# A change to a kernel

A Trainium2 kernel in raw Bass. Each change is traced through the code before it is run; then its result is given, and at the end why.

## The inputs

From the reference program:

~~~python
kernel_name = 'mk_decoder_preln_d4_seqx_r4_e8c41b'
~~~

The reference program's inputs, by name, type and shape:

~~~text
x: float32 [2, 1024, 256]
ctx_1024: float32 [2, 77, 256]
mask_BxS2_bk0: bool [2, 77]
mask_Bx1xSxS2_if1: int32 [2, 1, 1024, 77]
L0_attn_rms_scale: float32 [256]
L0_attn_split_scale: float32 [256]
L0_attn_W_K: float32 [256, 512]
L0_attn_W_ugg: float32 [256, 1536]
L0_attn_W_out: float32 [512, 256]
L0_xattn_g1: float32 [256]
L0_xattn_b1: float32 [256]
L0_xattn_g2: float32 [256]
L0_xattn_b2: float32 [256]
L0_xattn_Wq: float32 [256, 1024]
L0_xattn_Wkv: float32 [256, 2048]
L0_xattn_Wout: float32 [1024, 256]
L0_ffn_w1_w: float32 [1024, 256]
L0_ffn_w1_s: float32 [1024]
L0_ffn_w2_w: float32 [1024, 256]
L0_ffn_w2_s: float32 [1024]
L0_ffn_h1_w: float32 [1024, 1024]
L0_ffn_h1_s: float32 [1024]
L0_ffn_h2_w: float32 [1024, 1024]
L0_ffn_h2_s: float32 [1024]
L0_ffn_w3_w: float32 [256, 1024]
L0_ffn_w3_s: float32 [256]
L1_attn_w_qkv: float32 [256, 768]
L1_attn_w_out: float32 [512, 256]
L1_attn_alpha: float32 [16]
L1_attn_beta: float32 [16]
L1_xattn_fm_w: float32 [16, 16]
L1_xattn_fm_b: float32 [16]
L1_xattn_fc_w: float32 [256, 512]
L1_xattn_fc_b: float32 [256]
L1_ffn_gamma: float32 [256]
L1_ffn_beta: float32 [256]
L1_ffn_router_w: float32 [8, 256]
L1_ffn_W1: float32 [8, 256, 1024]
L1_ffn_W2: float32 [8, 1024, 256]
L2_attn_Wqkv: float32 [768, 256]
L2_attn_bqkv: float32 [768]
L2_attn_Wout: float32 [256, 256]
L2_attn_bout: float32 [256]
L2_attn_gamma: float32 [256]
L2_attn_beta: float32 [256]
L2_xattn_Wv: float32 [16, 16]
L2_xattn_Wk: float32 [16, 16]
L2_xattn_Wq: float32 [16, 16]
L2_xattn_Wo: float32 [256, 256]
L2_xattn_bo: float32 [256]
L2_ffn_weight: float32 [256, 256]
L2_ffn_gate_w: float32 [8, 256]
L2_ffn_lora_U: float32 [8, 16, 256]
L2_ffn_lora_V: float32 [8, 256, 16]
L3_attn_W_DQ: float32 [128, 16]
L3_attn_W_UQ: float32 [16, 128]
L3_attn_W_DKV: float32 [256, 16]
L3_attn_W_UKV: float32 [32, 256]
L3_attn_W_QR: float32 [64, 16]
L3_attn_W_KR: float32 [64, 16]
L3_attn_W_O: float32 [16, 16]
L3_attn_q_norm_w: float32 [16]
L3_attn_k_norm_w: float32 [16]
L3_xattn_Wq: float32 [256, 256]
L3_xattn_bq: float32 [256]
L3_xattn_Wk: float32 [256, 256]
L3_xattn_bk: float32 [256]
L3_xattn_Wv: float32 [256, 256]
L3_xattn_bv: float32 [256]
L3_xattn_Wo: float32 [256, 256]
L3_xattn_bo: float32 [256]
L3_ffn_weight: float32 [256, 256]
~~~

## The kernel

This version passes the check below. Parts that the changes do not touch are left out, as marked.

~~~python
import numpy as np
from contextlib import ExitStack
import concourse.bass as bass
from concourse import mybir
F32 = mybir.dt.float32
F32R = mybir.dt.float32r
ALU = mybir.AluOpType
ACT = mybir.ActivationFunctionType
AXX = mybir.AxisListType.X
ds = bass.ds
P = 128
B, S, D = 2, 1024, 256
NT = B * S // P
CH = 512
TC = CH // P
NC = B * S // CH
KD = D // P
# ... lines 18 to 20 left out
class Event:
    def __init__(self, nc, name):
        self.sem = nc.alloc_semaphore(name)
# ... lines 24 to 27 left out
    def at(self, it, k):
        return self.sem, self.base + it * self.per + k
    def end(self, iters=1):
        self.base += self.per * iters
class Banks:
    def __init__(self, g, fills):
        self.g = g
        self.bank, self.nth, self.per = {}, {}, [0] * 8
# ... lines 36 to 39 left out
    def free(self, name, it):
        b = self.bank[name]
        return self.g.bank_free[b], self.g.fills[b] + it * self.per[b] + self.nth[name]
    def full(self, name, it):
        b = self.bank[name]
        return self.g.bank_full[b], self.g.fills[b] + it * self.per[b] + self.nth[name] + 1
    def read(self, name, it):
        sem, n = self.free(name, it)
        return sem, n + 1
    def fill(self, name):
        return self.g.bank_full[self.bank[name]]
    def release(self, name):
        return self.g.bank_free[self.bank[name]]
    def end(self, iters=1):
        for b in range(8):
            self.g.fills[b] += self.per[b] * iters
class Chain:
    def __init__(self, eng, event, it):
        self.eng, self.event, self.it, self.n = eng, event, it, 0
    def __call__(self, ins):
        self.later(ins)
        self.wait(self.n)
    def later(self, ins):
        self.n += 1
        ins.then_inc(self.event.sem, 1)
    def wait(self, n):
        self.eng.wait_ge(*self.event.at(self.it, n))
    def close(self):
        assert self.n == self.event.per, (self.n, self.event.per)
class Kernel:
    def __init__(self, nc, ctx):
        self.nc = nc
        self.ctx = ctx
        self.events = {}
        self.names = {}
        self.fills = [1] * 8
# ... lines 76 to 78 left out
        self.ident = self.sb(ctx, "ident", [P, P])
# ... lines 80 to 82 left out
        self.mean = self.sb(ctx, "mean", [P, NT])
        self.rstd = self.sb(ctx, "rstd", [P, NT])
        self.std = self.sb(ctx, "std", [P, NT])
        self.bt = self.sb(ctx, "bt", [P, 3, NT])
# ... lines 87 to 89 left out
    def sb(self, ctx, name, shape, dt=F32):
        self.names[name] = n = self.names.get(name, 0) + 1
        return ctx.enter_context(self.nc.sbuf_tensor(name if n == 1 else f"{name}_{n}", shape, dt))
    def ev(self, name, per=1):
        e = self.events.get(name)
        if e is None:
            e = self.events[name] = Event(self.nc, name)
        e.begin(per)
        return e
    def bk(self, b):
        return self.ps[:, b, :]
def rows(w):
    return w.rearrange("(k p) n -> p k n", p=P)
def col(v):
    return v.rearrange("(k p) -> p k", p=P)
def load(eng, dst, src, event):
    eng.dma_start(dst, src).then_inc(event.sem, 16)
def opening(g, x):
# ... lines 108 to 112 left out
    with nc.Block() as block:
# ... lines 114 to 128 left out
        def _(pool):
            pool.memset(g.ident[:], 0.0).then_inc(zeroed.sem, 1)
# ... lines 131 to 136 left out
def ln_stats_vector(g, dve, src, n, spread, rooted, link):
    for t in range(n):
        ins = dve.bn_stats(g.bn[:, t, :], src[:, t, :])
    ins.then_inc(g.ev_bn.sem, 1)
    dve.wait_ge(*g.ev_bn.at(0, 1))
    bt = g.bt[:, :, 0:n]
# ... lines 143 to 151 left out
LN_LINKS = 3
def ln_stats_scalar(g, act, n, spread, rooted):
    act.wait_ge(*spread.at(0, 1))
    act.activation(g.std[:, 0:n], g.bt[:, 1, 0:n], ACT.Sqrt, scale=1.0 / D, bias=g.eps[:, 0:1])\
        .then_inc(rooted.sem, 1)
def ln_block(g, loads=None):
    nc = g.nc
    g.ev_bn = g.ev("bn_stats_done", 1)
    spread, rooted, step = g.ev("ln_variance", 1), g.ev("ln_root", 1), g.ev("ln_step", LN_LINKS)
# ... lines 161 to 175 left out
def normalise(g, dve, c, z4):
    for j in range(TC):
        t = ds(c * TC + j, 1)
        ins = dve.tensor_scalar(z4[:, j, :], g.x[:, t, :].rearrange("p a b -> p (a b)"), g.mean[:, t], g.rstd[:, t],
                                ALU.subtract, ALU.mult)
    return ins
def turn(g, pe, bk, it, names, src4):
    for k, name in enumerate(names):
        pe.wait_ge(*bk.free(name, it))
        for j in range(TC):
            ins = pe.transpose(g.ps[:, bk.bank[name], j * P:(j + 1) * P], src4[:, j, k * P:(k + 1) * P], g.ident[:])
        ins.then_inc(bk.fill(name), 1)
def twice_normalised(g, add, loads=None):
    nc = g.nc
    ln_block(g, loads)
    with nc.Block() as block:
        @block.vector
        def _(dve):
            for t in range(NT):
                dve.tensor_scalar(g.z[:, t, :], g.x[:, t, :], g.mean[:, t:t + 1], g.rstd[:, t:t + 1], ALU.subtract, ALU.mult)
    g.ev_bn = g.ev("bn_stats_done", 1)
    spread, rooted, step = g.ev("ln_variance", 1), g.ev("ln_root", 1), g.ev("ln_step", LN_LINKS)
    with nc.Block() as block:
        @block.vector
        def _(dve):
            link = Chain(dve, step, 0)
            ln_stats_vector(g, dve, g.z, NT, spread, rooted, link)
            link.close()
        @block.gpsimd
        def _(pool):
            if add:
                with pool.Fori(0, NC) as c:
                    t = ds(c * TC, TC)
                    pool.tensor_tensor(g.x[:, t, :], g.x[:, t, :], g.z[:, t, :], ALU.add)
        @block.scalar
        def _(act):
            ln_stats_scalar(g, act, NT, spread, rooted)
    for e in (g.ev_bn, spread, rooted, step):
        e.end()
# ... lines 215 to 250 stand in the diff
                sp.wait_ge(*cleared.at(0, 16))
            @block.gpsimd
# ... lines 253 to 352 stand in the diff
    PAIRS, G4 = 8, 4
    LP = L2 + 1
    NK = S // P
    TOK, NLN = B * S, NT + B
    SC = float(np.float32(1.0) / np.sqrt(np.sqrt(HD)).astype(np.float32))
    def lo(t):
        return t.bitcast(F32)
    with ExitStack() as ctx:
        sb = lambda n, s, dt=F32: g.sb(ctx, n, s, dt)
        zH, zL = sb("zH", [P, KD, TOK + B * LP], F32R), sb("zL", [P, KD, TOK + B * LP], F32R)
        wH, wL = sb("wH", [P, G4, 3, KD, 2 * P], F32R), sb("wL", [P, G4, 3, KD, 2 * P], F32R)
        wo = sb("wo", [P, PAIRS, D])
        mrow, mcol = sb("mrow", [P, B * L2]), sb("mcol", [L2, B])
        WQ, WK, WV = range(3)
        weights_in = [g.ev(f"weights{grp}_loaded", 64) for grp in range(G4)]
        with ExitStack() as inner:
            sb = lambda n, s, dt=F32: g.sb(inner, n, s, dt)
            ws = sb("ws", [P, G4, 3, KD, 2 * P])
            z, cx, zf = sb("z_all", [P, NLN, D]), sb("cx", [P, B, D]), sb("zf", [P, KD, TOK + B * LP])
            cols = sb("cols", [P, 4, KD])
            mrow_int, mcol_int = sb("mrow_int", [P, B * L2], mybir.dt.int32), sb("mcol_int", [L2, B], mybir.dt.int32)
            bn, bt, mean, rstd, std, both = (sb(n, [P, *w]) for n, w in (("bn18", (NLN, 6)), ("bt18", (3, NLN)), ("mean18", (NLN,)),
                                                                        ("rstd18", (NLN,)), ("std18", (NLN,)), ("both18", (NLN,))))
            CUT = [(c * CH, CH) for c in range(NC)] + [(TOK, B * LP)]
            bk = Banks(g, [(f"t{k}_{c}", 2 * (c % 2) + k) for c in range(NC + 1) for k in range(KD)])
            small_in, cx_in, zeroed = g.ev("w_loaded", 16 * 6), g.ev("ctx_loaded", 16), g.ev("ctx_zeroed", 1)
            stats, spread, rooted, step = g.ev("bn_stats_done", 1), g.ev("ln_variance", 2), g.ev("ln_root", 2), g.ev("ln_step", 6)
            z_made, zH_made = g.ev("z_made", NC + 1), g.ev("zH_made", KD * (NC + 1))
            wH_made = g.ev("wH_made", G4)
            with nc.Block() as block:
                @block.sync
                def _(sp):
                    sp.wait_ge(*zeroed.at(0, 1))
                    load(sp, cx[0:L2, :, :], ctx_rows.rearrange("b l d -> l b d"), cx_in)
                    for i, v in enumerate((g1, b1, g2, b2)):
# ... lines 388 to 402 left out
                def _(dve):
# ... lines 404 to 426 left out
                    dve.tensor_tensor(bt[:, 1, :], bt[:, 1, :], rstd[:], ALU.mult).then_inc(spread.sem, 1)
# ... lines 428 to 442 left out
                    dve.wait_ge(*small_in.at(0, 96))
# ... lines 444 to 464 left out
                def _(act):
                    for i in range(2):
                        act.wait_ge(*spread.at(0, i + 1))
                        act.activation(std[:], bt[:, 1, :], ACT.Sqrt, scale=1.0 / D, bias=g.eps[:, 0:1]).then_inc(rooted.sem, 1)
                    act.wait_ge(*small_in.at(0, 96))
                    for c, (c0, w) in enumerate(CUT):
                        at = 2 if c < NC else 0
                        for k in range(KD):
                            act.wait_ge(*bk.full(f"t{k}_{c}", 0))
                            act.activation(zf[:, k, c0:c0 + w], g.bk(bk.bank[f"t{k}_{c}"])[:, 0:w], ACT.Identity, scale=cols[:, at, k:k + 1],
                                           bias=cols[:, at + 1, k:k + 1]).then_inc(bk.release(f"t{k}_{c}"), 1)
                    for grp in range(G4):
                        act.wait_ge(*weights_in[grp].at(0, 64))
                        act.activation(wH[:, grp], ws[:, grp], ACT.Copy).then_inc(wH_made.sem, 1)
# ... lines 479 to 481 left out
        sb = lambda n, s, dt=F32: g.sb(ctx, n, s, dt)
# ... lines 483 to 488 left out
        RING = 4
# ... lines 490 to 492 left out
        Q, GROUPS = 2 * U, U // 2
# ... lines 494 to 527 left out
        fills = [(misc[o], 6 + i % 2) for i, o in enumerate(others)]
        fills += [(f"s{n}_{a}", (2 * n + a) % 3) for n in range(Q * NT9) for a in range(HN)] + [(f"o{q}", 3) for q in range(Q)]
        fills += [(f"m{q}_{i}_{a}", 4 + a) for q, i in items for a in range(HN)]
        bk = Banks(g, fills)
# ... lines 532 to 542 left out
        pv, added = g.ev("pv_done", Q * NK), g.ev("sums_added", Q * NK * HN)
        masked, step = g.ev("ctx_masked", Q), g.ev("dve_step", 2 * Q)
        inverted, scaled = g.ev("inverted", Q), g.ev("heads_scaled", Q)
        with nc.Block() as block:
            @block.gpsimd
            def _(pool):
                pool.memset(nm[:], 0.0).then_inc(zeroed.sem, 1)
                for n in range(Q * NT9):
# ... lines 551 to 553 left out
                    for a in range(HN):
                        now, r = acc[:, q % 2, a, :], keys_of(t)
                        pool.wait_ge(*bk.read(f"s{n}_{a}", 0))
                        if t == 1:
                            if q >= 2:
                                pool.wait_ge(*bk.full(misc["sums", q - 2, 0], 0))
                            pool.tensor_tensor(now, pf[:, (n - 1) % RING, a, :], pf[:, n % RING, a, :], ALU.add).then_inc(added.sem, 1)
                        else:
                            pool.wait_ge(*added.at(0, summed_after(n - 1) - HN + a + 1))
                            pool.tensor_tensor(now[0:r, :], now[0:r, :], pf[0:r, n % RING, a, :], ALU.add).then_inc(added.sem, 1)
            @block.tensor
            def _(pe):
                SIDE = (slice(0, HD), slice(HD, P))
                def scores(n):
                    q, t = divmod(n, NT9)
                    u, cc = divmod(q, 2)
                    if t == 0:
                        pe.wait_ge(*bk.read(misc["turn", q, 0], 0))
# ... lines 572 to 611 left out
                def other(kind, x, i):
# ... lines 613 to 615 left out
                    if kind == "sums":
                        pe.wait_ge(*added.at(0, HN * NK * (x + 1)))
# ... lines 618 to 672 left out
            def _(act):
                def probabilities(n):
                    q, t = divmod(n, NT9)
                    r = keys_of(t)
                    if n >= RING:
                        act.wait_ge(*used(n - RING))
                        act.wait_ge(*added.at(0, summed_after(n - RING + 1 if (n - RING) % NT9 == 0 else n - RING)))
                    for a in range(HN):
                        act.wait_ge(*bk.full(f"s{n}_{a}", 0))
                        bias = mcol[:, q // (2 * PAIRS):q // (2 * PAIRS) + 1] if t == NK else 0.0
                        act.activation(pf[0:r, n % RING, a, :], g.bk(bk.bank[f"s{n}_{a}"])[0:r, :], ACT.Exp, bias=bias)\
                            .then_inc(bk.release(f"s{n}_{a}"), 1)
                def heads_out(q):
# ... lines 686 to 688 left out
                    act.activation(oraw[:, q % 2, :], g.bk(3), ACT.Copy).then_inc(bk.release(f"o{q}"), 1)
                def other(kind, x, i):
# ... lines 691 to 695 left out
                    if kind == "sums":
                        if x:
                            act.wait_ge(*inverted.at(0, x))
                        act.activation(sums[:], src, ACT.Copy).then_inc(bk.release(name), 1)
                    elif kind == "turn":
                        act.activation(mrows[:, x % 2, :], src, ACT.Copy).then_inc(bk.release(name), 1)
# ... lines 702 to 706 left out
                    else:
                        c0, w = KCOLS[i]
                        act.activation((kH if kind == "k" else qH)[:, x % 2, c0:c0 + w], src[:, 0:w], ACT.Copy, scale=SC).then_inc(hi_made.sem, 1)
                one = g.eps[:, 2:3]
                act.activation(ones_r[:], one.broadcast_to([P, P]), ACT.Copy).then_inc(ones_made.sem, 1)
                act.activation(ones_f[:], one.broadcast_to([P, HD]), ACT.Copy).then_inc(ones_made.sem, 1)
# ... lines 713 to 727 left out
            def _(dve):
# ... lines 729 to 754 left out
                def other(kind, x, i):
                    name = misc[kind, x, i]
                    src = g.bk(bk.bank[name])
                    if kind in "kq":
                        c0, w = KCOLS[i]
                        hi, low = (kH, kL) if kind == "k" else (qH, qL)
# ... lines 761 to 764 left out
                    elif kind == "y":
# ... lines 766 to 768 left out
                        xt = g.x[:, t:t + 2, :]
# ... lines 770 to 778 left out
                def scale(q):
# ... lines 780 to 820 left out
def stage_l0_ffn(g, w1, s1, w2, s2, h1, hs1, h2, hs2, w3, s3):
    nc = g.nc
    H = 1024
    HB = H // P
    HALVES, HC = B, NC // B
    HT = HC * TC
    PASSES = ((0, 0), (1, 0), (0, 1))
    RING, GR, RAW = 3, 3, 2
    lo = lambda t: t.bitcast(F32)
    with ExitStack() as ctx:
        sb = lambda n, s, dt=F32: g.sb(ctx, n, s, dt)
        ga = [sb(f"ga_{n}", [P, HB, HC * CH], F32R) for n in ("hi", "lo")]
        gb = [sb(f"gb_{n}", [P, HB, HC * CH], F32R) for n in ("hi", "lo")]
        zT = [t[:, 0:KD, :] for t in gb]
        raw = sb("w_raw", [P, RAW, HB * P])
        ws = [sb(f"w_{n}", [P, RING, HB * P], F32R) for n in ("hi", "lo")]
        w3s = [sb(f"w3_{n}", [P, HB, D], F32R) for n in ("hi", "lo")]
        gf = sb("gf", [P, GR, CH])
        c1, c2, c3, c4, r3 = sb("c1", [P, HB]), sb("c2", [P, HB]), sb("c3", [P, HB]), sb("c4", [P, HB]), sb("r3", [P, D])
        z4, ys = sb("z4", [P, TC, D]), sb("ys", [P, 2, D])
# ... lines 841 to 850 left out
        def block_load(sp, m):
# ... lines 852 to 858 left out
            cols = slice(f * P, (f + 1) * P)
# ... lines 860 to 874 left out
        LAYER = HB * HC
        piece = lambda h, layer, i: (h * 3 + layer) * LAYER + i
        fills = []
# ... lines 878 to 885 left out
        bk = Banks(g, fills)
# ... lines 887 to 891 left out
        NP_ = HALVES * 3 * LAYER
        c_in, raw_in = g.ev("w_loaded", 16 * 5), [g.ev(f"raw_loaded{r}", landed[len(order) - RAW + (r - len(order)) % RAW]) for r in range(RAW)]
        w_hi, w_lo = g.ev("w_hi_made", len(order)), g.ev("w_lo_made", len(order))
        z_made, z_hi = g.ev("z_made", NC), g.ev("zT_hi_made", NC * KD)
        gated, g_hi, g_lo = g.ev("gated_made", HALVES * LAYER), g.ev("g_hi_made", HALVES * LAYER), g.ev("g_lo_made", NP_)
# ... lines 897 to 903 left out
        with nc.Block() as block:
# ... lines 905 to 916 left out
            def _(pe):
# ... lines 918 to 951 left out
                def output(h):
# ... lines 953 to 1034 left out
            def _(dve):
                def split_lo(item):
                    dve.wait_ge(*w_hi.at(0, place[item] + 1))
                    src, hi = block_views(item, 0)
# ... lines 1039 to 1044 left out
                def normalised(c):
                    if c:
                        dve.wait_ge(*bk.full(f"t1_{c - 1}", 0))
                    normalise(g, dve, c, z4).then_inc(z_made.sem, 1)
# ... lines 1049 to 1104 left out
        for ev in (c_in, *raw_in, w_hi, w_lo, z_made, z_hi, gated, g_hi, g_lo, x_added):
            ev.end()
def stage_l1_attn(g, w_qkv, w_out, alpha, beta, headsum):
    nc = g.nc
    HD, NH, NI, NB = 16, 8, 2 * KD, NC // B
    ORDER = [0, 2, 1, 3]
    with ExitStack() as ctx:
        sb = lambda n, s: g.sb(ctx, n, s)
        wq, wo, hs = sb("wq", [P, KD, 3 * D]), sb("wo", [P, NI, D]), sb("hs", [P, P])
        decay, none = sb("decay", [P, 2, KD]), sb("none", [P, 1])
        shift = sb("shift", [P, NT])
        summed, spread_back = sb("summed", [P, NI, 32]), sb("spread_back", [P, NI, P])
        z, zT = sb("z", [P, TC, D]), sb("zT", [P, KD, CH])
# ... lines 1118 to 1123 left out
        fills = [("turned", 4)]
# ... lines 1125 to 1127 left out
        bk = Banks(g, fills)
        small_in, wq_in, wo_in = g.ev("decay_heads_loaded", 48), g.ev("wqkv_loaded", 16), g.ev("wout_loaded", 16)
        sig_made, decay_made, sum_made, none_made = g.ev("decay_sigmoid", 1), g.ev("decay_made", 1), g.ev("head_sums_made", 1), g.ev("none_made", 2)
        g.ev_bn = g.ev("bn_stats_done", 1)
        spread, rooted, step, shift_made = g.ev("ln_variance", 1), g.ev("ln_root", 1), g.ev("dve_step", LN_LINKS), g.ev("ln_shift", 1)
        z_made, ex_made, pos_made, phi = g.ev("z_made", NC), g.ev("exp_made", 4 * NC), g.ev("pos_made", 4 * NC), g.ev("phi_made", 4 * NC)
# ... lines 1134 to 1178 left out
                def output(c):
                    pe.wait_ge(*wo_in.at(0, 16))
                    for j in range(TC):
                        pe.wait_ge(*bk.free(f"y{j}_{c}", 0))
                        pe.wait_ge(*y_made.at(0, TC * c + j + 1))
                        for i in range(NI):
                            ins = pe.matmul(g.bk(4 + j)[:, 0:D], num[:, c % 2, i, j * P:(j + 1) * P], wo[:, i, :], start=i == 0, stop=i == NI - 1)
                        ins.then_inc(bk.fill(f"y{j}_{c}"), 1)
# ... lines 1187 to 1209 left out
                def normalised(c):
                    if c:
                        act.wait_ge(*bk.full(f"t1_{c - 1}", 0))
                    for j in range(TC):
                        t = TC * c + j
                        ins = act.activation(z[:, j, :], g.x[:, t, :], ACT.Identity, scale=g.rstd[:, t:t + 1], bias=shift[:, t:t + 1])
                    ins.then_inc(z_made.sem, 1)
# ... lines 1217 to 1315 left out
                def added(c):
                    for j in range(TC):
                        dve.wait_ge(*bk.full(f"y{j}_{c}", 0))
                        xt = g.x[:, TC * c + j, :]
                        dve.tensor_tensor(xt, xt, g.bk(4 + j)[:, 0:D], ALU.add).then_inc(bk.release(f"y{j}_{c}"), 1)
# ... lines 1321 to 1367 left out
def stage_ctx_attn(g, kind, ctxT, Wq, Wk, Wv, bq, bk_, bv, Wo, bo, sgn=None, sgn_row=None, mask=None):
    nc = g.nc
    G, W, NL = 4, 512, B * L2
    NB = NC // B
    RING = 3
    dense = kind != "exp"
    NQ = 2 if dense else G
    PER = G // NQ
    blocks = lambda f: range(KD) if kind == "plain" else ((f,) if dense else (f // 2,))
    scale = {"exp": 1.0 / 16, "mask": 1.0 / 16, "plain": 1.0 / 4}[kind]
    with ExitStack() as ctx:
        sb = lambda n, s, dt=F32: g.sb(ctx, n, s, dt)
        wq, wk, wv, wo = sb("wq", [P, KD, W]), sb("wk", [P, KD, W]), sb("wv", [P, KD, W]), sb("wo", [P, NQ, D])
# ... lines 1381 to 1383 left out
        z4, zT, qT = sb("z4", [P, TC, D]), sb("zT", [P, KD, CH]), sb("qT", [P, 2, NQ, CH])
# ... lines 1385 to 1426 left out
        fills = [(f"k{f}", f) for f in range(NQ)] + [(f"v{b}", 4 + b) for b in range(B)]
# ... lines 1428 to 1439 left out
        bk = Banks(g, fills)
        w_first, w_then, w_last = g.ev("w_loaded", 16 * len(first)), g.ev("w_then_loaded", 16 * len(then)), g.ev("w_last_loaded", 16 * len(last))
        g.ev_bn = g.ev("bn_stats_done", 1)
        spread, rooted = g.ev("ln_variance", 1), g.ev("ln_root", 1)
        prepared, counted, closed = g.ev("mask_made", 1), g.ev("rows_counted", 1), g.ev("weights_closed_up", 2)
        z_made, bias_added = g.ev("z_made", NC), g.ev("x_biased", NC)
# ... lines 1446 to 1448 left out
        step = g.ev("dve_step", LN_LINKS + NT * (3 if kind == "mask" else 2) + (2 if dense else 1) + (2 if kind == "plain" else 0)
                    + (B if kind == "exp" else 0))
# ... lines 1451 to 1540 left out
                def output(c, i):
                    if i == 0:
                        for f in range(NQ):
                            pe.wait_ge(*bk.read(f"o{f}_{c}", 0))
                        pe.wait_ge(*w_last.at(0, 16 * len(last)))
                    name = f"y{i}_{c}"
                    pe.wait_ge(*bk.free(name, 0))
                    for a in range(2):
                        j = 2 * i + a
                        for f in range(NQ):
                            ins = pe.matmul(g.bk(bk.bank[name])[:, a * D:(a + 1) * D], oT[:, f, j * P:(j + 1) * P], wo[:, f, :],
                                            start=f == 0, stop=f == NQ - 1)
                    ins.then_inc(bk.fill(name), 1)
# ... lines 1554 to 1657 left out
                def normalised(c):
                    if c:
                        dve.wait_ge(*bk.full(f"t1_{c - 1}", 0))
                    normalise(g, dve, c, z4).then_inc(z_made.sem, 1)
# ... lines 1662 to 1704 left out
                def added(c, i):
                    dve.wait_ge(*bias_added.at(0, c + 1))
                    name = f"y{i}_{c}"
                    dve.wait_ge(*bk.full(name, 0))
                    xt = g.x[:, c * TC + 2 * i:c * TC + 2 * i + 2, :]
                    dve.tensor_tensor(xt, xt, g.bk(bk.bank[name]).rearrange("p (a d) -> p a d", d=D), ALU.add).then_inc(bk.release(name), 1)
# ... lines 1711 to 1765 left out
        for ev in (w_first, w_then, w_last, g.ev_bn, spread, rooted, prepared, counted, closed, z_made, bias_added, s_full, e_made, exp_made, inverted,
                   p_made, k_odd, v_step, v_made, step):
# ... lines 1768 to 1773 left out
        ins = dve.bn_stats(g.bn[:, t, :], src[:, t, :])
    ins.then_inc(g.ev_bn.sem, 1)
    dve.wait_ge(*g.ev_bn.at(0, 1))
    bt, rstd, both = g.bt[:, :, 0:n], g.rstd[:, 0:n], g.rstd_both[:, 0:n]
# ... lines 1778 to 1790 left out
LN_TWICE_LINKS = 6
# ... lines 1792 to 1795 left out
def stage_l1_ffn(g, gamma, beta, rw, W1, W2):
    nc = g.nc
    H = 1024
    HB = H // P
    RING = 4
# ... lines 1801 to 1803 left out
        sb = lambda n, s, dt=F32: g.sb(ctx, n, s, dt)
        w1a, w2a = sb("w1a", [P, E8 * KD, H]), sb("w2a", [P, E8 * HB, D])
        gm, bt, rws = sb("gm", [P, KD]), sb("bt_", [P, KD]), sb("rws", [P, KD, E8])
# ... lines 1807 to 1809 left out
        grow, shift = sb("grow", [P, NT]), sb("shift", [P, NT])
        zT = sb("zT", [P, 2, KD, CH])
        lg, pr, mx, sm = sb("lg", [P, NT, E8]), sb("pr", [P, NT, E8]), sb("mx", [P, NT]), sb("sm", [P, NT])
        rank, cmp_, sel, first = (sb(n, [P, NT, E8]) for n in ("rank", "cmp_", "sel", "first"))
        upper, ones, keep = sb("upper", [P, P]), sb("ones", [P, P]), sb("keep", [P, E8, NT])
# ... lines 1815 to 1823 left out
        fills = [(f"t{k}_{c}", 2 * (c % 2) + k) for c in range(NC) for k in range(KD)] + [(f"lg{c}", 4 + c % 2) for c in range(NC)]
# ... lines 1825 to 1835 left out
        bk = Banks(g, fills)
        first_in, w_in, stored = g.ev("w_loaded", 16 * 3), g.ev("expert_loaded", 32 * E8), g.ev("x_stored", 16)
        g.ev_bn = g.ev("bn_stats_done", 1)
        spread, rooted = g.ev("ln_variance", 2), g.ev("ln_root", 2)
        z_made, consts, x_made = g.ev("z_made", NC), g.ev("route_consts", 1), g.ev("x_made", 1)
        expd, chosen, routed = g.ev("router_exp", 1), g.ev("experts_chosen", 1), g.ev("routed", 1)
        step, filled = g.ev("dve_step", LN_TWICE_LINKS + 1 + 7 + 2 * E8 + 16), g.ev("const_step", 5)
# ... lines 1843 to 1924 left out
                def output(i, e):
                    pe.wait_ge(*bk.free(f"y{i}", 0))
                    for f in range(HB):
                        if f % (HB // 2) == 0:
                            pe.wait_ge(*bk.read(f"h{i}_{f // (HB // 2)}", 0))
                        ins = pe.matmul(g.bk(4 + i % 2)[:, 0:D], hT[:, i % 2, f, :],
                                        w2a[:, ds(e * HB + f, 1), :].rearrange("p a n -> p (a n)"), start=f == 0, stop=f == HB - 1)
                    ins.then_inc(bk.fill(f"y{i}"), 1)
# ... lines 1933 to 2059 left out
                dve.sem_inc(bk.release("before"), 1)
# ... lines 2061 to 2080 left out
        for ev in (first_in, w_in, stored, g.ev_bn, spread, rooted, z_made, consts, x_made, expd, chosen, routed, step, filled, placed, landed,
                   *row_in, y_added):
            ev.end()
def stage_l2_attn(g, Wq, Wk, Wv, bq, bk_, bv, Wo, bo, gamma, beta, causal, same_head):
    nc = g.nc
    NH, HD, VW, VP, G = 16, 16, 17, 32, 4
    FE = 1e-4
    NB = NH // KD
    BLOCKS = [("k", 0), ("k", 1), ("q", 0), ("q", 1)]
    with ExitStack() as ctx:
        sb = lambda n, s, dt=F32: g.sb(ctx, n, s, dt)
        out = sb("attn_out", [P, NT, D])
        rg, rb = sb("rg", [P, D]), sb("rb", [P, D])
        wq, wk, wv, wo = (sb(n, [P, KD, D]) for n in ("wq", "wk", "wv", "wo"))
# ... lines 2095 to 2099 left out
        z, zT = sb("z", [P, 2, TC, D]), sb("zT", [P, 2, KD, CH])
# ... lines 2101 to 2130 left out
        bk = Banks(g, [("bias", 0)] + [(n, 4 + i % 4) for i, n in enumerate(names)] + [(f"a{r}_{t}", r) for t in range(NT) for r in range(G)])
        b_in, kq_in, w_in = g.ev("bias_loaded", 32), g.ev("kq_weights_loaded", 64), g.ev("w_loaded", 96)
        made, bias_dense = g.ev("consts_made", 2), g.ev("bias_dense", 1)
        emptied = g.ev("values_state_emptied", 3)
        g.ev_bn = g.ev("bn_stats_done", 1)
        spread, rooted, step = g.ev("ln_variance", 2), g.ev("ln_root", 2), g.ev("dve_step", 2 * LN_LINKS + NT)
        z_made, ex_made, pos_made = g.ev("z_made", NT), g.ev("exp_made", 4 * NC), g.ev("pos_made", 4 * NC)
# ... lines 2138 to 2141 left out
        def nth(n, c, i):
            return 4 * c + BLOCKS.index((n, i)) + 1
# ... lines 2144 to 2276 left out
                def output(t):
                    pe.wait_ge(*bk.read(f"ot{t}", 0))
                    pe.wait_ge(*bk.free(f"w{t}", 0))
                    for k in range(KD):
                        ins = pe.matmul(g.bk(bk.bank[f"w{t}"])[:, 0:D], oT[:, k, :], wo[:, k, :], start=k == 0, stop=k == KD - 1)
                    ins.then_inc(bk.fill(f"w{t}"), 1)
# ... lines 2283 to 2385 left out
                def normalised(t):
                    c = t // TC
                    if c >= 2:
                        dve.wait_ge(*bk.full(f"t{c - 2}_1", 0))
                    dve.tensor_scalar(z[:, c % 2, t % TC, :], g.x[:, t, :], g.mean[:, t:t + 1], g.rstd[:, t:t + 1], ALU.subtract, ALU.mult).then_inc(z_made.sem, 1)
# ... lines 2391 to 2469 left out
        sb = lambda n, s: g.sb(ctx, n, s)
        w, gus, v = sb("w", [P, KD, D]), sb("gus", [P, KD, ER]), sb("v", [P, D])
        z, zT = sb("z", [P, 2, TC, D]), sb("zT", [P, 3, KD, CH])
        t, gate, mx = sb("t", [P, 2, TC, E * R]), sb("gate", [P, TC, E]), sb("mx", [P, TC])
        tT = sb("tT", [P, CH])
        fills = []
# ... lines 2476 to 2478 left out
        bk = Banks(g, fills)
        gate_in, w_in = g.ev("gates_loaded", 16), g.ev("w_loaded", 32)
# ... lines 2481 to 2492 left out
                def turn_tokens(c):
                    pe.wait_ge(*z_made.at(0, c + 1))
                    for k in range(KD):
                        pe.wait_ge(*bk.free(f"t{k}_{c}", 0))
                        for j in range(TC):
                            ins = pe.transpose(g.bk(k)[:, j * P:(j + 1) * P], z[:, c % 2, j, k * P:(k + 1) * P], g.ident[:])
                        ins.then_inc(bk.fill(f"t{k}_{c}"), 1)
# ... lines 2500 to 2559 left out
                def normalised(c):
                    if c >= 2:
                        dve.wait_ge(*bk.full(f"t{KD - 1}_{c - 2}", 0))
                    for j in range(TC):
                        i = TC * c + j
                        ins = dve.tensor_scalar(z[:, c % 2, j, :], g.x[:, i, :], g.mean[:, i:i + 1], g.rstd[:, i:i + 1], ALU.subtract, ALU.mult)
                    ins.then_inc(z_made.sem, 1)
# ... lines 2567 to 2591 left out
                def added(c):
                    for i in range(TC * c, TC * (c + 1)):
                        dve.wait_ge(*bk.full(f"y{i}", 0))
                        dve.tensor_tensor(g.x[:, i, :], g.x[:, i, :], g.bk(bk.bank[f"y{i}"])[:, 0:D], ALU.add).then_inc(bk.release(f"y{i}"), 1)
# ... lines 2596 to 2609 left out
def stage_l3_ffn(g, W, out):
    nc = g.nc
    with ExitStack() as ctx:
# ... lines 2613 to 2615 left out
        STORE = 2
# ... lines 2617 to 2631 left out
                def turn_tokens(c):
                    pe.wait_ge(*z_made.at(0, c + 1))
                    for k in range(KD):
                        pe.wait_ge(*bk.free(f"t{k}_{c}", 0))
                        for j in range(TC):
                            ins = pe.transpose(g.bk(k)[:, j * P:(j + 1) * P], z[:, c % 2, j, k * P:(k + 1) * P], g.ident[:])
                        ins.then_inc(bk.fill(f"t{k}_{c}"), 1)
# ... lines 2639 to 2665 left out
                def normalised(c):
                    if c >= 2:
                        dve.wait_ge(*bk.full(f"t{KD - 1}_{c - 2}", 0))
                    for j in range(TC):
                        i = TC * c + j
                        ins = dve.tensor_scalar(z[:, c % 2, j, :], g.x[:, i, :], g.mean[:, i:i + 1], g.rstd[:, i:i + 1], ALU.subtract, ALU.mult)
                    ins.then_inc(z_made.sem, 1)
# ... lines 2673 to 2684 left out
def stage_l3_attn(g, DQ, UQ, DKV, UKV, QR, KR, same_head, norm_w, WO, neg):
    nc = g.nc
    NH, HD, G, VW = 16, 16, 4, 32
    ST = S // P
    NB2 = NH // 2
    with ExitStack() as ctx:
# ... lines 2691 to 2777 left out
                    def turn_tokens(t):
                        pe.wait_ge(*z_made.at(0, t + 1))
                        pe.wait_ge(*bk.free(f"t{t}", 0))
                        for k in range(KD):
                            ins = pe.transpose(g.bk(0)[:, k * P:(k + 1) * P], z[:, t % 2, k * P:(k + 1) * P], g.ident[:])
                        ins.then_inc(bk.fill(f"t{t}"), 1)
                    def project(t):
                        pe.wait_ge(*bk.read(f"t{t}", 0))
                        pe.wait_ge(*bk.free(f"p{t}", 0))
                        if t >= 2:
                            pe.wait_ge(*v_made.at(0, t - 1))
                        for k in range(KD):
                            ins = pe.matmul(pj(t)[:, k, :], zT[:, t % 2, k, :], w[:], start=True, stop=True)
                        ins.then_inc(bk.fill(f"p{t}"), 1)
# ... lines 2792 to 2907 left out
        NI = B * G
        SLOTS = [(0, kt) for kt in range(TC)] + [(1, kt) for kt in range(ST)]
        NS = len(SLOTS)
# ... lines 2911 to 3265 left out
~~~

## The check

Each version is built for the chip and then run in the instruction-level simulator with its race detector on. The run must end, and the outputs must be finite and agree with the reference within bounds. A version can fail by a data race, a semaphore race, a deadlock, NaN or inf, wrong values, a read of memory that it has not written, or a refusal by the build. The simulator fills memory that was never written with NaN and refuses most reads of bytes that still belong to an earlier tile.

## Change 1, to the kernel above

~~~diff
--- before.py
+++ after.py
@@ -215,36 +215,48 @@
 def stage_l0_attn(g, rms, split, W_K, W_ugg, W_out):
     nc = g.nc
     H = 512
-    HB = H // P
+    HB, NB = H // P, NC // B
+    PASSES = ((0, 0), (1, 0), (0, 1))
+    f32 = lambda t: t.bitcast(F32)
     with ExitStack() as ctx:
-        sb = lambda n, s: g.sb(ctx, n, s)
-        wk, wu, wo = sb("wk", [P, KD, H]), sb("wu", [P, KD, 3 * H]), sb("wo", [P, HB, D])
+        sb = lambda n, s, dt=F32: g.sb(ctx, n, s, dt)
+        raw, wo = sb("w_raw", [P, KD, 4, H]), sb("wo", [P, HB, D])
+        ws = [sb(f"w_{n}", [P, KD, 4, H], F32R) for n in ("hi", "lo")]
+        zs = [sb(f"zT_{n}", [P, 2, KD, CH], F32R) for n in ("hi", "lo")]
         rs, sps, gain = sb("rs", [P, KD]), sb("sps", [P, KD]), sb("gain", [P, KD])
-        z4, xn4 = sb("z4", [P, TC, D]), sb("xn4", [P, TC, D])
-        sq, ss, rn = sb("sq", [P, TC, D]), sb("ss", [P, TC]), sb("rn", [P, TC])
-        zT = sb("zT", [P, KD, CH])
-        keep = sb("keep", [P, HB, CH + 1])
+        ms, rn, grow, shift = sb("ms", [P, NT]), sb("rn", [P, NT]), sb("grow", [P, NT]), sb("shift", [P, NT])
+        xn = sb("xn", [P, 2, TC, D])
+        keep, carry = sb("keep", [P, HB, CH + 1]), sb("carry", [P, HB])
         gi, go = sb("gi", [P, HB, CH]), sb("go", [P, HB, CH])
-        u, sc, yT = sb("u", [P, HB, CH]), sb("sc", [P, HB, CH]), sb("yT", [P, HB, CH])
-        carry = sb("carry", [P, HB])
+        u, sc, yT = sb("u", [P, HB, CH]), sb("sc", [P, HB, CH]), sb("yT", [P, 2, HB, CH])
         pad = sb("pad", [P, MOE_ROW])
+        KIND = {"k": 0, "u": 1, "i": 2, "o": 3}
+        fills = [(f"t{k}_{c}", 4 + k) for c in range(NC) for k in range(KD)] + [(f"y{i}", 6 + i % 2) for i in range(NT)]
+        fills += [(f"{n}{f}_{c}", i) for c in range(NC) for f in range(HB) for i, n in enumerate("kiuo")]
+        bk = Banks(g, fills)
+        small_in, wo_in = g.ev("gains_loaded", 32), g.ev("wout_loaded", 16)
+        block_in = [g.ev(f"block_loaded{f}", 16 * 3) for f in range(HB)]
+        w_hi, w_lo, gain_made = g.ev("w_hi_made", HB), g.ev("w_lo_made", HB), g.ev("gain_made", 1)
         padded, cleared = g.ev("pad_made", 1), g.ev("rows_cleared", 16)
-        bk = Banks(g, [("t0", 0), ("t1", 1)] + [(f"{n}{f}", (f % 2) * 4 + i) for f in range(HB)
-                                                for i, n in enumerate("kiuo")]
-                   + [(f"y{j}", j) for j in range(TC)])
-        w_in, gain_made = g.ev("w_loaded", 16 * 5), g.ev("gain_made", 1)
-        z_made, norm_made, xn_made = g.ev("z_made", 1), g.ev("norm_made", 2), g.ev("xn_made", 1)
-        z_added, step, gated = g.ev("z_added", 1), g.ev("dve_step", 3 + 2 * HB), g.ev("gated_made", HB)
-        def load_weights(sp):
-            load(sp, rs[:], rms, w_in)
-            load(sp, sps[:], split, w_in)
-            load(sp, wk[:], rows(W_K), w_in)
-            load(sp, wu[:], rows(W_ugg), w_in)
-            load(sp, wo[:], rows(W_out), w_in)
-        ln_block(g, load_weights)
+        g.ev_bn = g.ev("bn_stats_done", 1)
+        spread, rooted, step = g.ev("ln_variance", 1), g.ev("ln_root", 1), g.ev("dve_step", LN_LINKS + 3 + HB * NC)
+        squared, ms_rooted, scales_made = g.ev("mean_square", 2), g.ev("mean_square_root", 1), g.ev("grow_shift_made", 1)
+        z_made, z_hi, grown = g.ev("z_made", NC), g.ev("zT_hi_made", KD * NC), g.ev("x_grown", NC)
+        seeded, scanned, gated = g.ev("scan_seeded", 2 * HB * NC), g.ev("scan_made", HB * NC), g.ev("gated_made", HB * NC)
+        nth = lambda c, f: HB * c + f + 1
+        block_of = lambda t, f: t[:, :, :, f * P:(f + 1) * P].rearrange("p k n h -> p (k n) h")
         with nc.Block() as block:
             @block.sync
             def _(sp):
+                for f in range(HB):
+                    cols = slice(f * P, (f + 1) * P)
+                    load(sp, raw[:, :, 0, cols], rows(W_K)[:, :, cols], block_in[f])
+                    for k in range(KD):
+                        load(sp, raw[:, k, 1:4, cols], rows(W_ugg)[:, k, :].rearrange("p (n h) -> p n h", n=3)[:, :, cols], block_in[f])
+                    if f == 0:
+                        load(sp, rs[:], rms, small_in)
+                        load(sp, sps[:], split, small_in)
+                load(sp, wo[:], rows(W_out), wo_in)
                 sp.wait_ge(*padded.at(0, 1))
                 sp.dma_start(g.moe_rows.rearrange("(i p) r -> p i r", p=P), pad[:].unsqueeze(1).broadcast_to([P, MOE_TILES, MOE_ROW]))\
                     .then_inc(cleared.sem, 16)
@@ -253,100 +265,175 @@
             def _(pool):
                 pool.memset(pad[:, 0:MOE_ID], 0.0)
                 pool.memset(pad[:, MOE_ID:].bitcast(mybir.dt.int32), 1 << 20).then_inc(padded.sem, 1)
-                with pool.Fori(0, NC) as c:
-                    pool.wait_ge(*z_made.at(c, 1))
-                    pool.tensor_tensor(g.x[:, ds(c * TC, TC), :], g.x[:, ds(c * TC, TC), :], z4[:], ALU.add)\
-                        .then_inc(z_added.sem, 1)
+                for c in range(NC):
+                    for f in range(HB):
+                        if c:
+                            pool.wait_ge(*scanned.at(0, nth(c - 1, f)))
+                        if c % NB:
+                            pool.tensor_copy(carry[:, f:f + 1], sc[:, f, CH - 1:CH]).then_inc(seeded.sem, 1)
+                            pool.tensor_copy(keep[:, f, 0:1], keep[:, f, CH:CH + 1]).then_inc(seeded.sem, 1)
+                        else:
+                            pool.memset(carry[:, f:f + 1], 0.0).then_inc(seeded.sem, 1)
+                            pool.memset(keep[:, f, 0:1], 0.0).then_inc(seeded.sem, 1)
             @block.tensor
             def _(pe):
-                pe.wait_ge(*w_in.at(0, 80))
-                with pe.Fori(0, NC) as c:
-                    pe.wait_ge(*xn_made.at(c, 1))
-                    turn(g, pe, bk, c, ("t0", "t1"), xn4)
-                    pe.wait_ge(*bk.read("t0", c))
-                    pe.wait_ge(*bk.read("t1", c))
-                    for f in range(HB):
-                        for n in "kiuo":
-                            name = f"{n}{f}"
-                            w = wk if n == "k" else wu[:, :, {"u": 0, "i": H, "o": 2 * H}[n]:{"u": 0, "i": H, "o": 2 * H}[n] + H]
-                            pe.wait_ge(*bk.free(name, c))
-                            for k in range(KD):
-                                ins = pe.matmul(g.bk(bk.bank[name]), w[:, k, f * P:(f + 1) * P], zT[:, k, :],
-                                                start=k == 0, stop=k == KD - 1)
-                            ins.then_inc(bk.fill(name), 1)
-                    pe.wait_ge(*gated.at(c, HB))
+                def turn_tokens(c):
+                    pe.wait_ge(*z_made.at(0, c + 1))
+                    for k in range(KD):
+                        pe.wait_ge(*bk.free(f"t{k}_{c}", 0))
+                        for j in range(TC):
+                            ins = pe.transpose(g.bk(4 + k)[:, j * P:(j + 1) * P], xn[:, c % 2, j, k * P:(k + 1) * P], g.ident[:])
+                        ins.then_inc(bk.fill(f"t{k}_{c}"), 1)
+                def project(c, f):
+                    if c == 0:
+                        pe.wait_ge(*w_lo.at(0, f + 1))
+                    if f == 0:
+                        for k in range(KD):
+                            pe.wait_ge(*bk.read(f"t{k}_{c}", 0))
+                    for n in "kiuo":
+                        name = f"{n}{f}_{c}"
+                        pe.wait_ge(*bk.free(name, 0))
+                        for k in range(KD):
+                            for p, (sw, sz) in enumerate(PASSES):
+                                ins = pe.matmul(g.bk(bk.bank[name]), ws[sw][:, k, KIND[n], f * P:(f + 1) * P], zs[sz][:, c % 2, k, :],
+                                                start=k == 0 and p == 0, stop=k == KD - 1 and p == len(PASSES) - 1)
+                        ins.then_inc(bk.fill(name), 1)
+                def output(c):
                     for j in range(TC):
-                        pe.wait_ge(*bk.free(f"y{j}", c))
+                        name = f"y{TC * c + j}"
+                        pe.wait_ge(*bk.free(name, 0))
                         for f in range(HB):
-                            ins = pe.matmul(g.bk(j)[:, 0:D], yT[:, f, j * P:(j + 1) * P], wo[:, f, :],
-                                            start=f == 0, stop=f == HB - 1)
-                        ins.then_inc(bk.fill(f"y{j}"), 1)
+                            if j == 0:
+                                pe.wait_ge(*gated.at(0, nth(c, f)))
+                            ins = pe.matmul(g.bk(bk.bank[name])[:, 0:D], yT[:, c % 2, f, j * P:(j + 1) * P], wo[:, f, :], start=f == 0, stop=f == HB - 1)
+                        ins.then_inc(bk.fill(name), 1)
+                turn_tokens(0)
+                for c in range(NC):
+                    project(c, 0)
+                    if c == 1:
+                        pe.wait_ge(*wo_in.at(0, 16))
+                    if c:
+                        output(c - 1)
+                    project(c, 1)
+                    if c + 1 < NC:
+                        turn_tokens(c + 1)
+                    project(c, 2)
+                    project(c, 3)
+                output(NC - 1)
             @block.scalar
             def _(act):
+                def high_weights(f):
+                    act.wait_ge(*block_in[f].at(0, 48))
+                    act.activation(block_of(ws[0], f), block_of(raw, f), ACT.Copy).then_inc(w_hi.sem, 1)
+                def high_tokens(c):
+                    for k in range(KD):
+                        act.wait_ge(*bk.full(f"t{k}_{c}", 0))
+                        act.activation(zs[0][:, c % 2, k, :], g.bk(4 + k), ACT.Copy, scale=gain[:, k:k + 1]).then_inc(z_hi.sem, 1)
+                def grow_rows(c):
+                    act.wait_ge(*z_made.at(0, c + 1))
+                    for t in range(TC * c, TC * (c + 1)):
+                        ins = act.activation(g.x[:, t, :], g.x[:, t, :], ACT.Identity, scale=grow[:, t:t + 1], bias=shift[:, t:t + 1])
+                    ins.then_inc(grown.sem, 1)
+                high_weights(0)
+                ln_stats_scalar(g, act, NT, spread, rooted)
+                act.wait_ge(*squared.at(0, 1))
+                act.activation(rn[:], ms[:], ACT.Sqrt, scale=1.0 / D).then_inc(ms_rooted.sem, 1)
+                high_weights(1)
                 act.wait_ge(*gain_made.at(0, 1))
-                with act.Fori(0, NC) as c:
-                    act.wait_ge(*z_made.at(c, 1))
-                    for j in range(TC):
-                        ins = act.activation(sq[:, j, :], z4[:, j, :], ACT.Square, accum_out=ss[:, j:j + 1])
-                    ins.then_inc(norm_made.sem, 1)
-                    act.wait_ge(*norm_made.at(c, 1))
-                    act.activation(rn[:], ss[:], ACT.Sqrt, scale=1.0 / D).then_inc(norm_made.sem, 1)
-                    act.wait_ge(*bk.full("t0", c))
-                    act.activation(zT[:, 0, :], g.bk(0), ACT.Copy, scale=gain[:, 0:1]).then_inc(bk.release("t0"), 1)
+                high_tokens(0)
+                high_weights(2)
+                high_weights(3)
+                act.wait_ge(*scales_made.at(0, 1))
+                for c in range(NC):
                     for f in range(HB):
                         for n, dst in (("k", keep[:, f, 1:CH + 1]), ("i", gi[:, f, :]), ("o", go[:, f, :])):
-                            name = f"{n}{f}"
-                            act.wait_ge(*bk.full(name, c))
+                            name = f"{n}{f}_{c}"
+                            act.wait_ge(*bk.full(name, 0))
+                            if n == "k":
+                                act.wait_ge(*seeded.at(0, 2 * nth(c, f)))
+                            if n == "i" and c:
+                                act.wait_ge(*bk.read(f"u{f}_{c - 1}", 0))
+                            if n == "o" and c:
+                                act.wait_ge(*gated.at(0, nth(c - 1, f)))
                             act.activation(dst, g.bk(bk.bank[name]), ACT.Sigmoid).then_inc(bk.release(name), 1)
+                        if f == 0:
+                            grow_rows(c)
+                        if f == 1 and c + 1 < NC:
+                            high_tokens(c + 1)
             @block.vector
             def _(dve):
-                dve.wait_ge(*w_in.at(0, 80))
+                link = Chain(dve, step, 0)
+                def low_weights(f):
+                    dve.wait_ge(*w_hi.at(0, f + 1))
+                    dve.tensor_tensor(block_of(ws[1], f), block_of(raw, f), f32(block_of(ws[0], f)), ALU.subtract).then_inc(w_lo.sem, 1)
+                def low_tokens(c):
+                    for k in range(KD):
+                        dve.wait_ge(*z_hi.at(0, KD * c + k + 1))
+                        dve.scalar_tensor_tensor(zs[1][:, c % 2, k, :], g.bk(4 + k), gain[:, k:k + 1], f32(zs[0][:, c % 2, k, :]), ALU.mult, ALU.subtract)\
+                            .then_inc(bk.release(f"t{k}_{c}"), 1)
+                def normalised(c):
+                    if c >= 2:
+                        dve.wait_ge(*bk.full(f"t{KD - 1}_{c - 2}", 0))
+                    for j in range(TC):
+                        t = TC * c + j
+                        ins = dve.tensor_scalar(xn[:, c % 2, j, :], g.x[:, t, :], g.mean[:, t:t + 1], rn[:, t:t + 1], ALU.subtract, ALU.mult)
+                    ins.then_inc(z_made.sem, 1)
+                def gates(c, f):
+                    dve.wait_ge(*bk.full(f"u{f}_{c}", 0))
+                    dve.wait_ge(*bk.read(f"i{f}_{c}", 0))
+                    dve.tensor_tensor(u[:, f, :], g.bk(bk.bank[f"u{f}_{c}"]), gi[:, f, :], ALU.mult).then_inc(bk.release(f"u{f}_{c}"), 1)
+                    dve.wait_ge(*bk.read(f"u{f}_{c}", 0))
+                    dve.wait_ge(*bk.read(f"k{f}_{c}", 0))
+                    link(dve.scalar_tensor_tensor(u[:, f, :], keep[:, f, 1:CH + 1], 1.0, u[:, f, :], ALU.subtract, ALU.mult))
+                    dve.wait_ge(*seeded.at(0, 2 * nth(c, f)))
+                    dve.tensor_tensor_scan(sc[:, f, :], keep[:, f, 0:CH], u[:, f, :], carry[:, f:f + 1], ALU.mult, ALU.subtract).then_inc(scanned.sem, 1)
+                    dve.wait_ge(*scanned.at(0, nth(c, f)))
+                    dve.wait_ge(*bk.read(f"o{f}_{c}", 0))
+                    if c >= 2:
+                        dve.wait_ge(*bk.full(f"y{TC * (c - 1) - 1}", 0))
+                    dve.tensor_tensor(yT[:, c % 2, f, :], sc[:, f, :], go[:, f, :], ALU.mult).then_inc(gated.sem, 1)
+                def added(c):
+                    dve.wait_ge(*grown.at(0, c + 1))
+                    for t in range(TC * c, TC * (c + 1)):
+                        dve.wait_ge(*bk.full(f"y{t}", 0))
+                        dve.tensor_tensor(g.x[:, t, :], g.x[:, t, :], g.bk(bk.bank[f"y{t}"])[:, 0:D], ALU.add).then_inc(bk.release(f"y{t}"), 1)
+                ln_stats_vector(g, dve, g.x, NT, spread, rooted, link)
+                link(dve.tensor_tensor(ms[:], g.bt[:, 1, :], g.rstd[:], ALU.mult))
+                dve.tensor_tensor(ms[:], ms[:], g.rstd[:], ALU.mult).then_inc(squared.sem, 1)
+                dve.tensor_scalar(grow[:], g.rstd[:], 1.0, None, ALU.add)
+                dve.scalar_tensor_tensor(shift[:], g.mean[:], -1.0, g.rstd[:], ALU.mult, ALU.mult).then_inc(scales_made.sem, 1)
+                dve.wait_ge(*ms_rooted.at(0, 1))
+                link(dve.tensor_scalar(rn[:], rn[:], 1e-8, None, ALU.add))
+                link(dve.reciprocal(rn[:], rn[:]))
+                dve.tensor_tensor(rn[:], rn[:], g.rstd[:], ALU.mult).then_inc(squared.sem, 1)
+                dve.wait_ge(*squared.at(0, 2))
+                normalised(0)
+                dve.wait_ge(*small_in.at(0, 32))
                 dve.tensor_tensor(gain[:], rs[:], sps[:], ALU.mult).then_inc(gain_made.sem, 1)
+                low_weights(0)
                 dve.wait_ge(*gain_made.at(0, 1))
-                with dve.Fori(0, B) as b:
-                    dve.memset(keep[:, :, 0:1], 0.0)
-                    dve.memset(carry[:], 0.0)
-                    with dve.Fori(0, NC // B) as h:
-                        c = b * (NC // B) + h
-                        link = Chain(dve, step, c)
-                        dve.wait_ge(*z_added.at(c, 0))
-                        normalise(g, dve, c, z4).then_inc(z_made.sem, 1)
-                        dve.wait_ge(*norm_made.at(c, 2))
-                        link(dve.tensor_scalar(rn[:], rn[:], 1e-8, None, ALU.add))
-                        link(dve.reciprocal(rn[:], rn[:]))
-                        for j in range(TC):
-                            ins = dve.tensor_scalar(xn4[:, j, :], z4[:, j, :], rn[:, j:j + 1], None, ALU.mult)
-                        ins.then_inc(xn_made.sem, 1)
-                        dve.wait_ge(*bk.full("t1", c))
-                        dve.tensor_scalar(zT[:, 1, :], g.bk(1), gain[:, 1:2], None, ALU.mult)\
-                            .then_inc(bk.release("t1"), 1)
-                        for f in range(HB):
-                            dve.wait_ge(*bk.full(f"u{f}", c))
-                            dve.wait_ge(*bk.read(f"i{f}", c))
-                            dve.tensor_tensor(u[:, f, :], g.bk(bk.bank[f"u{f}"]), gi[:, f, :], ALU.mult)\
-                                .then_inc(bk.release(f"u{f}"), 1)
-                            dve.wait_ge(*bk.read(f"u{f}", c))
-                            link(dve.scalar_tensor_tensor(u[:, f, :], keep[:, f, 1:CH + 1], 1.0, u[:, f, :],
-                                                          ALU.subtract, ALU.mult))
-                            link(dve.tensor_tensor_scan(sc[:, f, :], keep[:, f, 0:CH], u[:, f, :],
-                                                        carry[:, f:f + 1], ALU.mult, ALU.subtract))
-                            dve.wait_ge(*bk.read(f"o{f}", c))
-                            dve.tensor_tensor(yT[:, f, :], sc[:, f, :], go[:, f, :], ALU.mult)\
-                                .then_inc(gated.sem, 1)
-                        dve.tensor_scalar(keep[:, :, 0:1], keep[:, :, CH:CH + 1], 1.0, None, ALU.mult)
-                        link(dve.tensor_scalar(carry[:], sc[:, :, CH - 1], 1.0, None, ALU.mult))
-                        dve.wait_ge(*z_added.at(c, 1))
-                        for j in range(TC):
-                            dve.wait_ge(*bk.full(f"y{j}", c))
-                            xt = g.x[:, ds(c * TC + j, 1), :]
-                            dve.tensor_tensor(xt, xt, g.bk(j)[:, 0:D].rearrange("p (a n) -> p a n", a=1), ALU.add)\
-                                .then_inc(bk.release(f"y{j}"), 1)
-                        link.close()
-        bk.end(NC)
-        for e in (w_in, gain_made, padded, cleared):
+                low_tokens(0)
+                low_weights(1)
+                normalised(1)
+                low_weights(2)
+                low_weights(3)
+                for c in range(NC):
+                    gates(c, 0)
+                    gates(c, 1)
+                    if c:
+                        added(c - 1)
+                    gates(c, 2)
+                    if c + 1 < NC:
+                        low_tokens(c + 1)
+                    gates(c, 3)
+                    if c + 2 < NC:
+                        normalised(c + 2)
+                added(NC - 1)
+                link.close()
+        bk.end()
+        for e in (small_in, wo_in, *block_in, w_hi, w_lo, gain_made, padded, cleared, g.ev_bn, spread, rooted, step, squared, ms_rooted, scales_made,
+                  z_made, z_hi, grown, seeded, scanned, gated):
             e.end()
-        for e in (z_made, norm_made, xn_made, z_added, step, gated):
-            e.end(NC)
 def stage_l0_xattn(g, ctx_rows, mask_row, mask_col, g1, b1, g2, b2, Wq, Wk, Wv, Wo):
     nc = g.nc
     HN, HD = 2, 64
~~~

### Trace

**Step 1, the hunks.**
- Setup: `wk`, `wu`, `z4`, `xn4`, `sq`, `ss`, `zT` go. `raw`, F32R `ws` and `zs`, per-token `ms`, `rn`, `grow`, `shift`, and two-slot `xn` and `yT` arrive. Banks: projections k, i, u, o on 0 to 3, `t{k}_{c}` on 4 and 5, `y{i}` on `6 + i % 2`. `ln_block` is folded into the main block.
- Sync: three loads per weight block, two gain loads, `wo`, then the row clearing.
- Pool: seeds `carry` and `keep[:, f, 0:1]` instead of adding z to x.
- Tensor: `turn_tokens`, three-pass `project`, `output`, in an unrolled order.
- Scalar: high halves, square roots, sigmoids, `grow_rows`.
- Vector: statistics, low halves, `normalised`, `gates`, `added`, in an unrolled order.
- End: the event list and `bk.end()`.

**Step 2, counts.** `block_in[f]` is declared 16 * 3. One `W_K` load and two `W_ugg` loads give 48, which is what `act.wait_ge(*block_in[f].at(0, 48))` asks. `small_in` gets 2 * 16 = 32. `step` is `LN_LINKS + 3 + HB * NC`: one link for `ms`, two for `rn`, and 16 in the gates (HB = 4, NC = 4). `squared` has two increments, `seeded` has 2 * 16. These agree.

**Step 3, weight layout.** Is each kind in the right slot? `raw[:, k, 1:4, cols]` takes the three 512-column parts of `W_ugg` as u, i, o, and `KIND` maps u, i, o to 1, 2, 3. In `block_of`, k has step 4 * H and n has step H with count 4, so `(k n)` merges into one step. Shapes are [P, 8, 128] on both sides.

**Step 4, algebra.** `ms` is `bt1 * rstd * rstd`, where `ln_stats_scalar` treats `bt1` as D times the variance. The root with scale 1/D gives the RMS of z; adding 1e-8, inverting and multiplying by `rstd` gives the scale from centred x to `xn`. `grow = 1 + rstd` and `shift = -mean * rstd` give x + z. The end of `ln_stats_vector` stands in unprinted lines, so whether `rstd` is waited for there is not visible. Nothing printed contradicts it.

**Step 5, pool seeding.** Can act overwrite `keep[:, f, CH]` before the pool copies it? The sigmoid for k waits `seeded.at(0, 2 * nth(c, f))`, and for f = 0, c = 1 that is 10, which is both copies of that trip. The pool itself waits `scanned.at(0, nth(c - 1, f))`, so the scan has finished with `keep` and `carry`. At c = 2, `c % NB` is 0 and the memsets start the new batch. `sc` is rewritten only after the scan's own `seeded` wait. Ordered.

**Step 6, double buffers.** `xn` slot c % 2 is rewritten after `full(t1_{c-2})`, which the last transposes reading it raise. `zs` slot for c + 1 is written after `full(t{k}_{c+1})`, and those transposes follow `project(c-1, 3)` on TensorE. The Trainium skill's page "TensorE: Matmul & The Clock Gate" says matmuls start and complete in program order, so those readers are done. `gi` waits the release of `u{f}_{c-1}` and `go` waits `gated`. In the transpose banks, DVE reads only after `z_hi`, so act and DVE do not meet there.

**Step 7, operands.** `scalar_tensor_tensor` in `low_tokens` has one PSUM tensor, one SBUF tensor and an SBUF pointer scalar, all starting at partition 0. A projection output is 512 fp32, one bank. The pool touches SBUF only. Legal.

**Step 8, order of the first chunk.** Act: weights 0, root, `rn`, weights 1, tokens 0, weights 2 and 3. DVE: `normalised(0)`, gain, low 0, low tokens 0, low 1, `normalised(1)`, low 2 and 3. PE: `turn_tokens(0)`, `project(0,0)`, `project(0,1)`, `turn_tokens(1)`, `project(0,2)`, `project(0,3)`. Each of DVE's `gates(0,0)` to `gates(0,3)` finds its projection, and `low_tokens(1)` finds `z_hi` at 4 because act does `high_tokens(1)` after f = 1. Chunk 0 completes, with `gated` at 4.

**Step 9, chunk 1 on TensorE.** The order is `project(1,0)`, the wait on `wo_in`, `output(0)`, `project(1,1)`. `output(0)` makes y0, y1, y2, y3. Their banks are 6, 7, 6, 7. Each waits `pe.wait_ge(*bk.free(name, 0))`. With base F for a bank's count, y0 and y1 need F, while y2, the second fill of bank 6, has nth = 1 and needs F + 1. So y2 needs one release of bank 6 beyond the base.

**Step 10, who releases bank 6?** The only release of a y name is in `added`: `.then_inc(bk.release(f"y{t}"), 1)`. For c = 1 the DVE loop runs `gates(1,0)`, `gates(1,1)`, and only then `added(0)`. `gates(1,0)` is served, since `project(1,0)` precedes `output(0)`. `gates(1,1)` starts with `dve.wait_ge(*bk.full("u1_1"))` in effect, from `dve.wait_ge(*bk.full(f"u{f}_{c}", 0))`.

**Step 11, can `u1_1` be filled?** Its only fill is in `project(1,1)`, which follows `output(0)` on TensorE. Bank 2 fills go u0_0, u1_0, u2_0, u3_0, u0_1, u1_1, so the wait needs the sixth fill and only five exist. TensorE stands at y2 waiting for `added(0)`; DVE stands at `gates(1,1)` waiting for `project(1,1)`. Is another path open? Act waits for `k1_1`, also from `project(1,1)`; the pool waits at c = 2 for `scanned`. Neither increments bank 6. The cycle has no exit and depends on no timing.

**Step 12, remaining places.** `project(0,0)`'s F32R operands are written as F32R by act and DVE. `grow_rows(c)` follows `z_made.at(0, c + 1)`, and `added` follows `grown`. The event list contains all new events.

**Step 13, weighing.** Chunk 0 shows no printed fault in data, order or operands. Four output tiles go through two banks, while their draining is placed behind a gate whose projection is queued after the outputs. That stall is certain on every schedule, at c = 1, before any output exists. The forecast is a hang with TensorE at `free("y2")` and DVE at `full("u1_1")`.

Verdict before the run: it deadlocks (chance of passing: 3 in 100).

### Result

The version deadlocked.

~~~text
DeadlockException: Deadlock detected!
simulate(): machine quiescent with 52 timeline(s) still parked — deadlock:
  core 0 I-1104: parked on SemWait { wait: SyncWait { sync_type: semaphore, id: 102, ant_name: Some("bank_full2"), wait_mode: sem_ge_imm, wait_value: Some(7), wait_reg: None }, receive_overhead_ns: 11 }
  core 0 I-1304: parked on SemWait { wait: SyncWait { sync_type: semaphore, id: 97, ant_name: Some("barrier_Pool_Activation_PE_DVE_SP_release"), wait_mode: sem_ge_imm, wait_value: Some(1), wait_reg: None }, receive_overhead_ns: 0 }
  core 0 I-158: parked on SemWait { wait: SyncWait { sync_type: semaphore, id: 149, ant_name: Some("scan_made"), wait_mode: sem_ge_imm, wait_value: Some(6), wait_reg: None }, receive_overhead_ns: 35 }
[cut]
~~~

## Trying a fix

Steps 9 to 11 found it. `bank_full2` at 7 fits Vector's wait for `u1_1` (1 + 5 + 1), `scan_made` at 6 the pool's `nth(1, 1)`; both need `project(1, 1)`, behind `y2`. `added(0)` must precede `gates(1, 1)`. The message is cut before any bank 6 wait.

~~~diff
--- before.py
+++ after.py
@@ -420,7 +420,7 @@
                 for c in range(NC):
                     gates(c, 0)
-                    gates(c, 1)
                     if c:
                         added(c - 1)
+                    gates(c, 1)
                     gates(c, 2)
                     if c + 1 < NC:
~~~

Vector then drains in TensorE's order: `project(c, 0)` serves `gates(c, 0)`, and `output(c - 1)` meets `added(c - 1)`, which frees banks 6 and 7 for its third and fourth tiles. `grown` for that chunk was raised a chunk earlier. No count or size changes. The `yT` wait at c = 3 needs y7, made before `project(2, 1)`, so it holds. What remains is a race or a numerical fault that the deadlock hid, perhaps in left-out lines. Chance of passing: 86 in 100.

The patched version passed the check.

The run confirms that draining `added(c - 1)` before `gates(c, 1)` cures the deadlock; the patched version was not run on a chip. It gives up the placing of these adds behind `gates(c, 1)`. "`added(0)` must precede `gates(1, 1)`" is too strong: `output(c - 1)` could move behind `project(c, 1)` instead. `scan_made` at 6 may be Vector's own wait too. The base of 1 for bank 2 guesses at left-out lines.

## Why change 1 failed

When a producer waits to refill a bank, the drain it waits for must depend on nothing that the producer issues after that wait. The rule comes from the code: semaphore waits against each engine's program order. Before the change, y0 to y3 had banks 0 to 3, one fill each per chunk, and all of the chunk's projections came before them. A chip would hang too, since nothing in the cycle depends on the simulator (not run).

The trace in hindsight. The forecast was right. Steps 9 to 11 decided it, and they hold. Step 13's "before any output exists" is wrong for the output tiles: y0 and y1 are filled before TensorE stops at y2. The result fits a chunk 0 that runs through and a stop in chunk 1, and the patched version, which moves the adds alone, passed. Step 4 rested on the left-out end of `ln_stats_vector`; the patched version leaves that part alone, so the doubt is closed for the simulator.

To carry over. When a loop is unrolled and software-pipelined across engines, count the fills of each PSUM bank inside one producer call. If a bank is refilled, within that call or by a later one, check that the drain of its earlier fill does not wait for work that the producer issues after the refill.
